# Vector-engine order of first-layer-norm and masking work in step 0 of the software-pipelined delta-rule block

A Trainium2 kernel in raw Bass, reviewed for correctness before it was run.

## The reference

~~~python
import numpy as np
import jax
import jax.numpy as jnp
def _softmax(x, axis=-1):
    return jax.nn.softmax(x, axis=axis)
def _gelu(x):
    return jax.nn.gelu(x, approximate=True)
def _silu(x):
    return jax.nn.silu(x)
def _sigmoid(x):
    return jax.nn.sigmoid(x)
def _layernorm(x, axis=-1, eps=1e-05):
    m = jnp.mean(x, axis=axis, keepdims=True)
    v = jnp.var(x, axis=axis, keepdims=True)
    return (x - m) / jnp.sqrt(v + eps)
def _scatter_add(tgt, idx, src, axis=0):
    return tgt.at[idx].add(src)
def _segment_sum(src, seg, n):
    return jax.ops.segment_sum(src, seg, n)
kernel_name = 'mk_seq_postln_d1_jaxref_r4_d46044'
def setup_inputs(seed: int=0):
    np.random.seed(seed)
    _w = jnp.asarray
    def _L0_attn_setup():
        import jax, jax.numpy as jnp
        import numpy as np
        B, N, D, H = (2, 512, 256, 8)
        HD = D // H
        EPS = 1e-06
        def _interleave(a, b):
            return jnp.stack([a, b], axis=2).reshape(a.shape[0], 2 * a.shape[1], a.shape[2], a.shape[3])
        def _l2norm(x):
            return x / jnp.sqrt(jnp.sum(x * x, axis=-1, keepdims=True) + EPS)
        def _dense_rnn(x, Wq, Wk, Wv, Wf1, Wf2, Wbeta, Wog1, Wog2, norm_w, Wo):
            b, n, d = x.shape
            q = jax.nn.silu(x @ Wq)
            k = jax.nn.silu(x @ Wk)
            v = jax.nn.silu(x @ Wv)
            f = x @ Wf1 @ Wf2
            log_f = jax.nn.log_sigmoid(f)
            beta = jax.nn.sigmoid(x @ Wbeta) * 2.0
            shp = (b, n, H, HD)
            q, k, v, log_f = (t.reshape(shp) for t in (q, k, v, log_f))
            k = _l2norm(k)
            k_ = -beta[..., None] * k
            zero = jnp.zeros(shp, x.dtype)
            gk = _interleave(log_f, zero)
            a = _interleave(k_ * jnp.exp(log_f), k_)
            bb = _interleave(k, k)
            kk = _interleave(zero, k)
            vv = _interleave(zero, v)
            qq = _interleave(zero, q)
            seq = tuple((jnp.moveaxis(t, 1, 0) for t in (gk, a, bb, kk, vv, qq)))
            S0 = jnp.zeros((b, H, HD, HD), x.dtype)
            def step(S, inp):
                g, a_t, b_t, k_t, v_t, q_t = inp
                bS = jnp.einsum('bhk,bhkv->bhv', b_t, S)
                S = jnp.exp(g)[..., None] * S + a_t[..., None] * bS[:, :, None, :] + k_t[..., None] * v_t[:, :, None, :]
                o = jnp.einsum('bhk,bhkv->bhv', q_t, S)
                return (S, o)
            _, o = jax.lax.scan(step, S0, seq)
            o = jnp.moveaxis(o, 0, 1)[:, 1::2]
            out = o.reshape(b, n, d)
            gate = x @ Wog1 @ Wog2
            y = out * jax.nn.sigmoid(gate)
            yh = y.reshape(b, n, H, HD)
            yh = yh / jnp.sqrt(jnp.mean(yh * yh, axis=-1, keepdims=True) + EPS)
            y = yh.reshape(b, n, d) * norm_w
            return y @ Wo
        key = jax.random.key(seed)
        ks = jax.random.split(key, 11)
        std = 0.02
        w = lambda k, shape: jax.random.normal(k, shape, dtype=jnp.float32) * std
        return {'x': jax.random.normal(ks[0], (B, N, D), dtype=jnp.float32), 'Wq': w(ks[1], (D, D)), 'Wk': w(ks[2], (D, D)), 'Wv': w(ks[3], (D, D)), 'Wf1': w(ks[4], (D, HD)), 'Wf2': w(ks[5], (HD, D)), 'Wbeta': w(ks[6], (D, H)), 'Wog1': w(ks[7], (D, HD)), 'Wog2': w(ks[8], (HD, D)), 'norm_w': jnp.ones((D,), dtype=jnp.float32), 'Wo': w(ks[9], (D, D))}
    _L0_attn_in = _L0_attn_setup()
    def _L0_ffn_setup():
        import jax, jax.numpy as jnp
        import numpy as np
        ALPHA = 1.0
        key = jax.random.key(seed)
        ks = jax.random.split(key, 7)
        B, S, IN, OUT = (8, 2048, 256, 256)
        RANK, DDIM, UDIM = (4, 100, 50)
        return {'hidden_states': jax.random.normal(ks[0], (B, S, IN), dtype=jnp.float32), 'W': jax.random.normal(ks[1], (OUT, IN), dtype=jnp.float32) * 0.02, 'b': jax.random.normal(ks[2], (OUT,), dtype=jnp.float32) * 0.02, 'lora_down': jax.random.normal(ks[3], (RANK, DDIM), dtype=jnp.float32) * 0.1, 'lora_up': jax.random.normal(ks[4], (UDIM, RANK), dtype=jnp.float32) * 0.1, 'down_aux': jax.random.normal(ks[5], (DDIM, IN), dtype=jnp.float32) * 0.03, 'up_aux': jax.random.normal(ks[6], (OUT, UDIM), dtype=jnp.float32) * 0.03}
    _L0_ffn_in = _L0_ffn_setup()
    _d = {'L0_attn_x': _L0_attn_in['x'], 'L0_attn_Wq': _L0_attn_in['Wq'], 'L0_attn_Wk': _L0_attn_in['Wk'], 'L0_attn_Wv': _L0_attn_in['Wv'], 'L0_attn_Wf1': _L0_attn_in['Wf1'], 'L0_attn_Wf2': _L0_attn_in['Wf2'], 'L0_attn_Wbeta': _L0_attn_in['Wbeta'], 'L0_attn_Wog1': _L0_attn_in['Wog1'], 'L0_attn_Wog2': _L0_attn_in['Wog2'], 'L0_attn_norm_w': _L0_attn_in['norm_w'], 'L0_attn_Wo': _L0_attn_in['Wo'], 'L0_ffn_W': _L0_ffn_in['W'], 'L0_ffn_b': _L0_ffn_in['b'], 'L0_ffn_lora_down': _L0_ffn_in['lora_down'], 'L0_ffn_lora_up': _L0_ffn_in['lora_up'], 'L0_ffn_down_aux': _L0_ffn_in['down_aux'], 'L0_ffn_up_aux': _L0_ffn_in['up_aux']}
    _x0 = _d['L0_attn_x']
    _d['L0_attn_x'] = jax.random.normal(jax.random.fold_in(jax.random.key(seed), 1), (32, 512, 256), dtype=_x0.dtype)
    del _x0
    return _d
def reference(L0_attn_x, L0_attn_Wq, L0_attn_Wk, L0_attn_Wv, L0_attn_Wf1, L0_attn_Wf2, L0_attn_Wbeta, L0_attn_Wog1, L0_attn_Wog2, L0_attn_norm_w, L0_attn_Wo, L0_ffn_W, L0_ffn_b, L0_ffn_lora_down, L0_ffn_lora_up, L0_ffn_down_aux, L0_ffn_up_aux):
    def _L0_attn_ref(x, Wq, Wk, Wv, Wf1, Wf2, Wbeta, Wog1, Wog2, norm_w, Wo):
        import jax, jax.numpy as jnp
        import numpy as np
        B, N, D, H = (2, 512, 256, 8)
        HD = D // H
        EPS = 1e-06
        def _interleave(a, b):
            return jnp.stack([a, b], axis=2).reshape(a.shape[0], 2 * a.shape[1], a.shape[2], a.shape[3])
        def _l2norm(x):
            return x / jnp.sqrt(jnp.sum(x * x, axis=-1, keepdims=True) + EPS)
        def _dense_rnn(x, Wq, Wk, Wv, Wf1, Wf2, Wbeta, Wog1, Wog2, norm_w, Wo):
            b, n, d = x.shape
            q = jax.nn.silu(x @ Wq)
            k = jax.nn.silu(x @ Wk)
            v = jax.nn.silu(x @ Wv)
            f = x @ Wf1 @ Wf2
            log_f = jax.nn.log_sigmoid(f)
            beta = jax.nn.sigmoid(x @ Wbeta) * 2.0
            shp = (b, n, H, HD)
            q, k, v, log_f = (t.reshape(shp) for t in (q, k, v, log_f))
            k = _l2norm(k)
            k_ = -beta[..., None] * k
            zero = jnp.zeros(shp, x.dtype)
            gk = _interleave(log_f, zero)
            a = _interleave(k_ * jnp.exp(log_f), k_)
            bb = _interleave(k, k)
            kk = _interleave(zero, k)
            vv = _interleave(zero, v)
            qq = _interleave(zero, q)
            seq = tuple((jnp.moveaxis(t, 1, 0) for t in (gk, a, bb, kk, vv, qq)))
            S0 = jnp.zeros((b, H, HD, HD), x.dtype)
            def step(S, inp):
                g, a_t, b_t, k_t, v_t, q_t = inp
                bS = jnp.einsum('bhk,bhkv->bhv', b_t, S)
                S = jnp.exp(g)[..., None] * S + a_t[..., None] * bS[:, :, None, :] + k_t[..., None] * v_t[:, :, None, :]
                o = jnp.einsum('bhk,bhkv->bhv', q_t, S)
                return (S, o)
            _, o = jax.lax.scan(step, S0, seq)
            o = jnp.moveaxis(o, 0, 1)[:, 1::2]
            out = o.reshape(b, n, d)
            gate = x @ Wog1 @ Wog2
            y = out * jax.nn.sigmoid(gate)
            yh = y.reshape(b, n, H, HD)
            yh = yh / jnp.sqrt(jnp.mean(yh * yh, axis=-1, keepdims=True) + EPS)
            y = yh.reshape(b, n, d) * norm_w
            return y @ Wo
        return _dense_rnn(x, Wq, Wk, Wv, Wf1, Wf2, Wbeta, Wog1, Wog2, norm_w, Wo)
    def _L0_ffn_ref(hidden_states, W, b, lora_down, lora_up, down_aux, up_aux):
        import jax, jax.numpy as jnp
        import numpy as np
        ALPHA = 1.0
        lilora_weight = up_aux @ (lora_up @ (lora_down @ down_aux))
        base = jnp.einsum('bsi,oi->bso', hidden_states, W) + b
        delta = jnp.einsum('bsi,oi->bso', hidden_states, lilora_weight)
        return base + ALPHA * delta
    x = L0_attn_x
    x = _layernorm(x + _L0_attn_ref(x, L0_attn_Wq, L0_attn_Wk, L0_attn_Wv, L0_attn_Wf1, L0_attn_Wf2, L0_attn_Wbeta, L0_attn_Wog1, L0_attn_Wog2, L0_attn_norm_w, L0_attn_Wo), axis=-1)
    x = _layernorm(x + _L0_ffn_ref(x, L0_ffn_W, L0_ffn_b, L0_ffn_lora_down, L0_ffn_lora_up, L0_ffn_down_aux, L0_ffn_up_aux), axis=-1)
    return x
_drawn_inputs = setup_inputs
def setup_inputs(seed=0):
    import zlib
    import numpy as np
    out = dict(_drawn_inputs(seed))
    spreads = {'L0_attn_norm_w': (1.0, 0.2)}
    factors = {'L0_attn_Wf1': 8.0,
     'L0_attn_Wf2': 8.0,
     'L0_attn_Wbeta': 8.0,
     'L0_attn_Wog1': 8.0,
     'L0_attn_Wog2': 8.0,
     'L0_ffn_b': 2.921,
     'L0_ffn_lora_down': 2.957,
     'L0_ffn_lora_up': 3.34,
     'L0_ffn_down_aux': 3.099,
     'L0_ffn_up_aux': 3.086}
    for name, (base, spread) in spreads.items():
        noise = np.random.default_rng([zlib.crc32(name.encode()), seed]).standard_normal(out[name].shape)
        drawn = base * np.exp(spread * noise) if base else spread * noise
        out[name] = jnp.asarray(drawn.astype(out[name].dtype))
    for name, factor in factors.items():
        out[name] = (out[name] * factor).astype(out[name].dtype)
    return out
~~~

## The kernel before

This version deadlocked:

~~~text
DeadlockException: Deadlock detected!
simulate(): machine quiescent with 55 timeline(s) still parked — deadlock:
  core 0 I-1358: parked on SemWait { wait: SyncWait { sync_type: semaphore, id: 110, ant_name: Some("ht_filled"), wait_mode: sem_ge_imm, wait_value: Some(1), wait_reg: None }, receive_overhead_ns: 35 }
  core 0 I-1359: parked on DeviceAcquire { device: Engine { engine: Pool, component: WAIT_STAGE }, role: OTHER, parts: DeviceParts { mask: 65535, mode: 0 } }
  core 0 I-1361: parked on DeviceAcquire { device: Engine { engine: Pool, component: WAIT_STAGE }, role: OTHER, parts: DeviceParts { mask: 65535, mode: 0 } }
  core 0 I-1362: parked on DeviceAcquire { device: Engine { engine: Pool, component: WAIT_STAGE }, role: OTHER, parts: DeviceParts { mask: 65535, mode: 0 } }
  core 0 I-1365: parked on DeviceAcquire { device: Engine { engine: Pool, component: WAIT_STAGE }, role: OTHER, parts: DeviceParts { mask: 65535, mode: 0 } }
  core 0 I-282: parked on SemWait { wait: SyncWait { sync_type: semaphore, id: 164, ant_name: Some("p2_filled"), wait_mode: sem_ge_imm, wait_value: Some(18), wait_reg: None }, receive_overhead_ns: 0 }
  core 0 I-3042: parked on DeviceAcquire { device: Engine { engine: PE, component: WAIT_STAGE }, role: OTHER, parts: DeviceParts { mask: 65535, mode: 0 } }
[cut]
~~~

Parts that the change does not touch are left out, as marked.

~~~python
from contextlib import ExitStack
import numpy as np
import concourse.bass as bass
from concourse import mybir
ALU = mybir.AluOpType
ACT = mybir.ActivationFunctionType
F32 = mybir.dt.float32
I32 = mybir.dt.int32
P = 128
H, HD = 8, 32
D = H * HD
HF = D // P
HPH = P // HD
GB = 2
PAIRS = 16
SEG = 16
TB = 8
STEPS = 2
ROWS = TB * STEPS
RQ = ROWS + TB
BANK = 512
L2_EPS = 1e-6
RMS_EPS = 1e-6
LN_EPS = 1e-5
MAX_FALL = 2.0 ** 24
C_IDENT = 0
C_HEADS = C_IDENT + P
C_MINUS = C_HEADS + P
C_TAKE = C_MINUS + HD
C_EYE = C_TAKE + GB
C_EPS = C_EYE + ROWS * ROWS
C_LOAD = C_EPS + 5
C_EXPAND = C_LOAD
C_END = C_EXPAND + D
M_END = GB * TB
# ... lines 36 to 58 left out
def delta_block(nc, x, xt, wq, wk, wv, wf1, wf2, wbeta, wog1, wog2, norm_w, wo, ffn_wt, ffn_b,
                lora_down_t, lora_up_t, down_aux, up_aux_t, const_f, const_i, const_keep, out):
    G, TOK, _ = x.shape
    NT = PAIRS * SEG
    LEN = SEG // TB
    QI = 4
    QC = PAIRS // QI
    CH = LEN * QC
    CT = QI * HF
    TILES = CH * CT
    BLK = GB * PAIRS * LEN
    assert LEN == 2 and CH == 8 and TOK == GB * NT == BANK and GB * ROWS == HD and TILES * GB == P
    TT = TOK // P
    KT = D // P
    SLOTS = TB + 1
    SMALL = 2 * HD + H
    UQ, V = GB * RQ, GB * TB
    UQV = HF * (UQ + V)
    PAIR = 2
    NPAIR = CH // PAIR
    RANK, DD = lora_down_t.shape[1], lora_down_t.shape[0]
    UD = up_aux_t.shape[0]
    STAGES = {"v": (1, HF), "gate": (1, HF), "small": (2, 1), "ht": (-2, TT // 2), "k": (2, HF), "ff": (-2, TT // 2),
              "q": (2, HF), "beta": (2, HF), "f": (2, HF), "yss": (-1, HF), "kss": (2, HF), "nt": (1, 4),
              "wo": (-1, TT // 2), "tt": (1, 4)}
    PER_BANK = {s: GB if s == "nt" else 1 for s in STAGES}
    FILLS = [(s, i) for s in ("v", "small", "gate", "ht", "k", "ff", "q", "beta", "f", "nt", "yss", "kss", "wo", "tt")
             for i in range(STAGES[s][1])]
    RING = 3
    while len(FILLS) % RING:
        FILLS.append(None)
    AT = {f: n for n, f in enumerate(FILLS) if f}
    FIRST, LAST = 3, G - 3
    assert (LAST - FIRST) % 2 == 0
    with ExitStack() as ctx:
        def sb(name, shape, dt=F32):
            return ctx.enter_context(nc.sbuf_tensor(name, shape, dt))
        def signal(name, each, primed=0):
            made = Signal(ctx.enter_context(nc.semaphore(name)), each, primed)
# ... lines 98 to 165 left out
        psum = [ctx.enter_context(nc.psum_tensor(f"bank{i}", [P, BANK], F32)) for i in range(8)]
# ... lines 167 to 230 left out
        N_SET_UP = 12
# ... lines 232 to 632 left out
        def _(act):
# ... lines 634 to 684 left out
            def iteration(j, c):
                front, next_one, back, out_of = there(j + 2), there(j + 1), there(j - 1), there(j - 2)
                def scan_part(n):
                    if there(j) and not (isinstance(j, int) and j * CH + n == 0) or (there(j - 1) and n < 1):
# ... lines 689 to 696 left out
                query(0)
                if next_one:
                    low_part(j + 1, 0)
                if out_of:
                    spread(j - 2, 0)
                act.preload_act_table(ACT.Silu)
                if next_one:
                    for f in range(HF):
                        act.wait_ge(filled["v"].handle, filled["v"].at(j + 1, f + 1))
# ... lines 706 to 710 left out
                query(1)
                if next_one:
                    low_part(j + 1, 1)
                if front:
                    act.wait_ge(filled["small"].handle, filled["small"].at(j + 2, 1))
                    if next_one:
                        act.wait_ge(filled["gate"].handle, filled["gate"].at(j + 1, HF))
                    act.activation(small[0:SMALL, :], bank("small", 0)[0:SMALL, :],
                                   ACT.Copy).then_inc(drained["small"].handle, 1)
                if next_one:
                    if there(j - 1):
                        act.wait_ge(y_ready.handle, y_ready.at(j - 1, 1))
# ... lines 723 to 725 left out
                                       scale=0.5).then_inc(drained["gate"].handle, 1)
                if out_of:
                    for i in range(TT // 2):
                        act.wait_ge(filled["ht"].handle, filled["ht"].at(j - 2, i + 1))
                        act.activation(h_col[:, :, 2 * i * P:2 * (i + 1) * P],
                                       bank("ht", i)[:, :].rearrange("p (a t) -> p a t", a=KT),
                                       ACT.Copy).then_inc(drained["ht"].handle, 1)
                scan_part(2)
                query(2)
                if next_one:
                    low_part(j + 1, 2)
                if front:
                    for f in range(HF):
                        act.wait_ge(filled["k"].handle, filled["k"].at(j + 2, f + 1))
                        act.activation(k_col[:, f, :], bank("k", f)[:, :], ACT.Silu).then_inc(drained["k"].handle, 1)
                    act.wait_ge(drained["k"].handle, drained["k"].at(j + 2, HF))
                    act.activation(ss_col[:, :, :], k_col[:, :, :], ACT.Square).then_inc(k_squared.handle, 1)
                if back:
                    act.wait_ge(y_ready.handle, y_ready.at(j - 1, 1))
                    act.activation(r_col[:, :, :], y_col[:, :, :], ACT.Square).then_inc(y_squared.handle, 1)
                scan_part(3)
                query(3)
                if next_one:
                    low_part(j + 1, 3)
                if front:
                    for f in range(HF):
                        act.wait_ge(filled["q"].handle, filled["q"].at(j + 2, f + 1))
                        act.activation(q_col[:, f, :], bank("q", f)[:, :], ACT.Silu).then_inc(drained["q"].handle, 1)
                    for f in range(HF):
                        act.wait_ge(filled["beta"].handle, filled["beta"].at(j + 2, f + 1))
                        act.activation(kb_col[:, f, :], bank("beta", f)[:, :], ACT.Tanh,
                                       scale=0.5).then_inc(drained["beta"].handle, 1)
                act.preload_act_table_set("natural_log_exp_and_others")
                scan_part(4)
                query(4)
                if out_of:
                    spread(j - 2, 1)
                if front:
                    for f in range(HF):
                        act.wait_ge(filled["f"].handle, filled["f"].at(j + 2, f + 1))
                        act.activation(dd[:, f, :, 1:SLOTS], bank("f", f)[:, :].rearrange("p (n t) -> p n t", t=TB),
                                       ACT.Exp, scale=-1.0).then_inc(drained["f"].handle, 1)
                if next_one:
                    act.activation(inv[:, :, :, :], cf[:, C_EYE:C_EYE + ROWS * ROWS].rearrange(
                        "p (i j) -> p i j", i=ROWS).unsqueeze(2).to_broadcast([P, ROWS, HPH, ROWS]),
                                   ACT.Copy).then_inc(inv_set.handle, 1)
                    if out_of:
                        act.wait_ge(filled["ff"].handle, filled["ff"].at(j - 2, TT // 2))
                    for k in range(4):
                        act.wait_ge(filled["nt"].handle, filled["nt"].at(j + 1, k + 1))
                        src = bank("nt", k)[:, :].rearrange("p (i h b j) -> p i h b j", i=4, h=HPH, b=GB)
                        for b in range(GB):
                            half = slice(b * TILES, (b + 1) * TILES)
                            act.activation(low[half, 4 * k:4 * k + 4, :, :], src[half, :, :, b, :], ACT.Copy,
                                           scale=-1.0).then_inc(drained["nt"].handle, 1)
                scan_part(5)
                query(5)
                if out_of:
                    normalise(j - 2, 1, h_row)
                if front:
                    act.wait_ge(e_floored.handle, e_floored.at(j + 2, 1))
                    act.activation(dd[:, :, :, 1:SLOTS], dd[:, :, :, 1:SLOTS], ACT.Ln,
                                   bias=one).then_inc(f_logged.handle, 1)
                if back:
                    for f in range(HF):
                        act.wait_ge(filled["yss"].handle, filled["yss"].at(j - 1, f + 1))
                        act.activation(r_col[:, f, :], bank("yss", f)[:, :], ACT.Ln, scale=0.25 / HD,
                                       bias=eps_rms).then_inc(drained["yss"].handle, 1)
                    act.wait_ge(drained["yss"].handle, drained["yss"].at(j - 1, HF))
                    act.activation(r_col[:, :, :], r_col[:, :, :], ACT.Exp, scale=-0.5,
                                   bias=half_log).then_inc(yr_ready.handle, 1)
                if front:
                    for f in range(HF):
                        act.wait_ge(filled["kss"].handle, filled["kss"].at(j + 2, f + 1))
                        act.activation(ss_col[:, f, :], bank("kss", f)[:, :], ACT.Ln,
                                       bias=eps_l2).then_inc(drained["kss"].handle, 1)
                    act.wait_ge(drained["kss"].handle, drained["kss"].at(j + 2, HF))
                    act.activation(ss_col[:, :, :], ss_col[:, :, :], ACT.Exp, scale=-0.5).then_inc(r_ready.handle, 1)
                scan_part(6)
                query(6)
                if front:
                    act.wait_ge(centred.handle, centred.at(j + 2, 1))
                    act.activation(em[:, :, :, :], ep[:, :, :, :], ACT.Exp).then_inc(em_ready.handle, 1)
                    act.wait_ge(em_ready.handle, em_ready.at(j + 2, 1))
                    act.activation(ep[:, :, :, :], ep[:, :, :, :], ACT.Exp, scale=-1.0).then_inc(ep_ready.handle, 1)
                scan_part(7)
                query(7)
                if next_one:
                    act.wait_ge(solve_step.handle, solve_step.at(j + 1, 2 * (ROWS - 1)))
                    for b in range(GB):
                        half = slice(b * TILES, (b + 1) * TILES)
                        act.activation(both[half, :, :, b, :], inv[half, :, :, :], ACT.Copy).then_inc(inv_spread.handle, 1)
            for j in range(-2, FIRST):
                iteration(j, j % 2)
            with act.Fori(0, (LAST - FIRST) // 2) as p:
                for c in range(2):
                    iteration(p * 2 + (FIRST + c), (FIRST + c) % 2)
            for j in range(LAST, G + 2):
                iteration(j, j % 2)
        @block.vector
        def _(dve):
            until = dve.alloc_register("until")
            dve.wait_ge(weights_in.handle, n_weights)
            dve.wait_ge(lora_step.handle, 1)
            dve.tensor_copy(lora_a, psum[5][0:RANK, 0:D]).then_inc(lora_copied.handle, 1)
            dve.wait_ge(lora_step.handle, 2)
            dve.tensor_copy(lora_b, psum[6][0:UD, 0:D]).then_inc(lora_copied.handle, 1)
            dve.wait_ge(lora_step.handle, 2 + KT)
            for a in range(KT):
                dve.tensor_tensor(w_ffn[:, a, :], w_ffn[:, a, :], psum[7][:, a * D:(a + 1) * D],
                                  ALU.add).then_inc(lora_copied.handle, 1)
            dve.wait_ge(set_up.handle, N_SET_UP)
            outputs = o_col[:, :, :].rearrange("p f (b q n t) -> p q f b n t", b=GB, q=PAIRS, n=LEN)
            def update(j, c, n):
                m, own = (n - 2, c) if n >= 2 else (CH + n - 2, 1 - c)
                g = j if n >= 2 else j - 1
                qc, blk = m % QC, m // QC
                mine = state[:, qc, :, :, :]
                dve.wait_ge(p3_filled.handle, p3_filled.at(j, n + 1))
                if m == 0 and there(g - 1):
                    dve.wait_ge(y_ready.handle, y_ready.at(g - 1, 1))
                dve.wait_ge(qs_copied.handle, qs_copied.at(g, m + 1))
                for f in range(HF):
                    dst = outputs[:, qc * QI:(qc + 1) * QI, f, :, blk, :]
                    src = o_bank.rearrange("p (q f) (b t) -> p q f b t", f=HF, b=GB)[:, :, f, :, :]
                    more = qs[m % 4][:, :, :, :].rearrange("p (q f) b t -> p q f b t", f=HF)[:, :, f, :, :]
                    last = dve.tensor_tensor(dst, more, src, ALU.subtract)
                last.then_inc(o_added.handle, 1)
                dve.tensor_tensor(moved[:, :, :, :], mine, ds_bank, ALU.add).then_inc(s_added.handle, 1)
                if not (isinstance(g, int) and g == G - 1 and blk == 1):
                    if m == 0:
                        dve.wait_ge(edge_ready.handle, edge_ready.at(g, HF))
                    if m == QC:
                        dve.wait_ge(edge_ready.handle, edge_ready.at(g + 1, HF))
                    dve.wait_ge(s_added.handle, s_added.at(g, m + 1))
                    decay = edge[own][:, blk, qc * QI:(qc + 1) * QI, :, :].rearrange("p q f b -> p (q f b)")
                    dve.tensor_tensor(mine.rearrange("p m b v -> p (m b) v"),
                                      moved[:, :, :, :].rearrange("p m b v -> p (m b) v"),
                                      decay.unsqueeze(2).to_broadcast([P, CT * GB, HD]),
                                      ALU.mult).then_inc(state_ready.handle, 1)
            def turn_right_sides(j, n):
                dve.wait_ge(p1_filled.handle, p1_filled.at(j, n + 1))
                dve.wait_ge(p2_filled.handle, p2_filled.at(j, n + 1))
                dve.transpose(x_now[:, :, :], p1_bank[:, :, :, 0:ROWS]).then_inc(x_turned.handle, 1)
            def mask_pair(g, c, k):
                for i in reversed(range(PAIR)):
                    if i:
                        made = held(dve, until, a_filled.at(g, k + 1))
                        dve.wait_ge(set_up.handle, N_SET_UP)
                        dve.wait_ge(a_filled.handle, made)
                    else:
                        made = held(dve, until, low_copied.at(g, PAIR * k + 1))
                        dve.wait_ge(set_up.handle, N_SET_UP)
                        dve.wait_ge(low_copied.handle, made)
                    src = a_banks[i][:, :, :, ROWS:RQ]
                    dve.copy_predicated(chunk(aq[c], PAIR * k + i).rearrange("p m (b t) -> p m b t", b=GB),
                                        ci[:, :].rearrange("p (b t) -> p b t", b=GB).unsqueeze(1).to_broadcast(
                                            list(src.shape)), src).then_inc(aq_masked.handle, 1)
            def moments(g, ln, src):
                for t in range(TT):
                    dve.bn_stats(stats[:, ln, t, :], src[:, t, :]).then_inc(stats_ready[ln].handle, 1)
                made = held(dve, until, stats_ready[ln].at(g, TT))
                dve.wait_ge(set_up.handle, N_SET_UP)
                dve.wait_ge(stats_ready[ln].handle, made)
                for t in range(TT):
                    dve.bn_aggr(mean_var[:, ln, t, :], stats[:, ln, t, :]).then_inc(mean_ready[ln].handle, 1)
            def offsets(g, ln):
                dve.wait_ge(rstd_ready[ln].handle, rstd_ready[ln].at(g, 1))
                dve.scalar_tensor_tensor(shift[:, ln, :], mean_var[:, ln, :, 0], -1.0, rstd[:, ln, :], ALU.mult,
                                         ALU.mult).then_inc(shift_ready[ln].handle, 1)
            def solve(g, lo, hi):
                for p in range(lo, hi):
                    below, width = ROWS - 1 - p, p + 1
                    size = [P, below, HPH, width]
                    step = prod[:, p % 2, 0:below * HPH * width].rearrange("p (r k c) -> p r k c", r=below, c=width)
                    if p > 0:
                        dve.wait_ge(solve_step.handle, solve_step.at(g, 2 * p))
                    dve.tensor_tensor(step, low[:, p + 1:ROWS, :, p:p + 1].to_broadcast(size),
                                      inv[:, p:p + 1, :, 0:width].to_broadcast(size),
                                      ALU.mult).then_inc(solve_step.handle, 1)
                    dve.wait_ge(solve_step.handle, solve_step.at(g, 2 * p + 1))
                    dve.tensor_tensor(inv[:, p + 1:ROWS, :, 0:width], inv[:, p + 1:ROWS, :, 0:width], step,
                                      ALU.add).then_inc(solve_step.handle, 1)
            def iteration(j, c):
                front, next_one, back, out_of = there(j + 2), there(j + 1), there(j - 1), there(j - 2)
                def scan_part(n):
                    if there(j) and not (isinstance(j, int) and j * CH + n < 2) or (there(j - 1) and n < 2):
                        update(j, c, n)
                def turn_part(n):
                    if there(j):
                        turn_right_sides(j, n)
                if next_one:
                    for f in range(HF):
                        last = dve.tensor_tensor(by_token(uq_of(uqv[1 - c], f), RQ, slice(ROWS, RQ)),
                                                 tokens_of(q_col[:, f, :]), slots_of(ep, f, 1), ALU.mult)
                    last.then_inc(q_ready.handle, 1)
                scan_part(0)
                if out_of:
                    moments(j - 2, 0, x_row)
                turn_part(0)
                if out_of:
                    offsets(j - 2, 0)
                if next_one:
                    mask_pair(j + 1, 1 - c, 0)
                scan_part(1)
                if back:
                    dve.wait_ge(o_added.handle, o_added.at(j - 1, CH))
                    dve.wait_ge(drained["gate"].handle, drained["gate"].at(j - 1, HF))
                    dve.scalar_tensor_tensor(y_col[:, :, :], gate[1 - c][:, :, :], 1.0, o_col[:, :, :], ALU.add,
                                             ALU.mult).then_inc(y_ready.handle, 1)
                turn_part(1)
                if next_one:
                    mask_pair(j + 1, 1 - c, 1)
                scan_part(2)
                turn_part(2)
                if next_one:
                    mask_pair(j + 1, 1 - c, 2)
                    for i in range(2):
                        some = slice(i * TILES // 2, (i + 1) * TILES // 2)
                        last = dve.transpose(w_row[1 - c][:, some, :], w_col[:, some, :])
                    last.then_inc(w_turned.handle, 1)
                if out_of:
                    dve.wait_ge(bias_added.handle, bias_added.at(j - 2, TT))
                    for i in range(TT // 2):
                        dve.wait_ge(filled["ff"].handle, filled["ff"].at(j - 2, i + 1))
                        dve.tensor_tensor(h_row[:, 2 * i:2 * i + 2, :], h_row[:, 2 * i:2 * i + 2, :],
                                          bank("ff", i)[:, :].rearrange("p (t c) -> p t c", c=D),
                                          ALU.add).then_inc(drained["ff"].handle, 1)
                scan_part(3)
                turn_part(3)
                if next_one:
                    mask_pair(j + 1, 1 - c, 3)
                if out_of:
                    dve.wait_ge(drained["ff"].handle, drained["ff"].at(j - 2, TT // 2))
                    moments(j - 2, 1, h_row)
                scan_part(4)
                turn_part(4)
                if front:
                    dve.wait_ge(drained["f"].handle, drained["f"].at(j + 2, HF))
                    dve.tensor_scalar(dd[:, :, :, 1:SLOTS], dd[:, :, :, 1:SLOTS], MAX_FALL, None,
                                      ALU.min).then_inc(e_floored.handle, 1)
                if out_of:
                    offsets(j - 2, 1)
                scan_part(5)
                turn_part(5)
                if next_one:
                    dve.wait_ge(inv_set.handle, inv_set.at(j + 1, 1))
                    dve.wait_ge(drained["nt"].handle, drained["nt"].at(j + 1, 4 * GB))
                    solve(j + 1, 0, 3)
                if front:
                    flat = dd[:, :, :, :].rearrange("p f n s -> p (f n) s")
                    dve.wait_ge(f_logged.handle, f_logged.at(j + 2, 1))
                    for f in range(HF):
                        for i in range(2):
                            part = dd[:, f, i * BLK // 2:(i + 1) * BLK // 2, :].rearrange("p n s -> p (n s)")
                            dve.tensor_tensor_scan(part, carry[:, :, :].rearrange("p n s -> p (n s)"), part, 0.0,
                                                   ALU.mult, ALU.add).then_inc(summed.handle, 1)
                    dve.wait_ge(summed.handle, summed.at(j + 2, 2 * HF))
                    if there(j + 1):
                        dve.wait_ge(edge_ready.handle, edge_ready.at(j + 1, HF))
                        dve.wait_ge(tail_set.handle, tail_set.at(j + 1, 1))
                    dve.tensor_tensor(ep[:, :, :, :].rearrange("p f n s -> p (f n) s"), flat,
                                      flat[:, :, TB // 2:TB // 2 + 1].to_broadcast([P, HF * BLK, SLOTS]),
                                      ALU.subtract).then_inc(centred.handle, 1)
                scan_part(6)
                if back:
                    dve.wait_ge(yr_ready.handle, yr_ready.at(j - 1, 1))
                    for f in range(HF):
                        dve.scalar_tensor_tensor(y_col[:, f, :], y_col[:, f, :], norm_col[:, f:f + 1], r_col[:, f, :],
                                                 ALU.mult, ALU.mult).then_inc(y_normed.handle, 1)
                turn_part(6)
                if next_one:
                    solve(j + 1, 3, 9)
                scan_part(7)
                if back:
                    dve.wait_ge(x_row_in.handle, x_row_in.at(j - 1, 16))
                    for i in range(TT // 2):
                        dve.wait_ge(filled["wo"].handle, filled["wo"].at(j - 1, i + 1))
                        dve.tensor_tensor(x_row[:, 2 * i:2 * i + 2, :], x_row[:, 2 * i:2 * i + 2, :],
                                          bank("wo", i)[:, :].rearrange("p (t c) -> p t c", c=D),
                                          ALU.add).then_inc(drained["wo"].handle, 1)
                turn_part(7)
                if next_one:
                    solve(j + 1, 9, ROWS - 1)
                if front:
                    dve.wait_ge(r_ready.handle, r_ready.at(j + 2, 1))
                    dve.tensor_tensor(k_col[:, :, :], k_col[:, :, :], ss_col[:, :, :],
                                      ALU.mult).then_inc(k_normed.handle, 1)
                    dve.wait_ge(drained["beta"].handle, drained["beta"].at(j + 2, HF))
                    dve.wait_ge(k_normed.handle, k_normed.at(j + 2, 1))
                    dve.scalar_tensor_tensor(kb_col[:, :, :], kb_col[:, :, :], 1.0, k_col[:, :, :], ALU.add,
                                             ALU.mult).then_inc(kb_ready.handle, 1)
                    dve.wait_ge(em_ready.handle, em_ready.at(j + 2, 1))
                    for f in range(HF):
                        for s in range(STEPS):
                            last = dve.tensor_tensor(by_token(w_of(w_col, f), ROWS, slice(s, ROWS, STEPS)),
                                                     tokens_of(k_col[:, f, :]), slots_of(em, f, s), ALU.mult)
                    last.then_inc(w_ready.handle, 1)
                    dve.wait_ge(ep_ready.handle, ep_ready.at(j + 2, 1))
                    dve.wait_ge(kb_ready.handle, kb_ready.at(j + 2, 1))
                    if there(j):
                        dve.wait_ge(uqv_in.handle, uqv_in.at(j, 16 * CH))
                    for f in range(HF):
                        for s in range(STEPS):
                            last = dve.tensor_tensor(by_token(uq_of(uqv[c], f), RQ, slice(s, ROWS, STEPS)),
                                                     tokens_of(kb_col[:, f, :]), slots_of(ep, f, s), ALU.mult)
                    last.then_inc(u_ready.handle, 1)
            for j in range(-2, FIRST):
                iteration(j, j % 2)
            with dve.Fori(0, (LAST - FIRST) // 2) as p:
                for c in range(2):
                    iteration(p * 2 + (FIRST + c), (FIRST + c) % 2)
            for j in range(LAST, G + 2):
                iteration(j, j % 2)
_ARGS = ["x", "xt", "Wq", "Wk", "Wv", "Wf1", "Wf2", "Wbeta", "Wog1", "Wog2", "norm_w", "Wo", "ffn_wt", "ffn_b",
         "lora_down_t", "lora_up_t", "down_aux", "up_aux_t", "const_f", "const_i",
         "const_keep"]
def kernel(**inputs):
    import concourse.bacc as _bacc
    from concourse import mybir as _mybir
    from concourse.bass_utils import run_bass_kernel_spmd as _run
    a = {k: np.asarray(v) for k, v in inputs.items()}
    x = a["L0_attn_x"]
    batches, length, width = x.shape
    segments = length // SEG
    grid = (batches // (GB * PAIRS), GB * PAIRS, segments, SEG, width)
    grouped = x.reshape(grid).transpose(0, 2, 1, 3, 4).reshape(-1, GB * PAIRS * SEG, width)
    laid = {"x": grouped, "xt": grouped.reshape(-1, width).T,
            "ffn_wt": a["L0_ffn_W"].T, "ffn_b": a["L0_ffn_b"],
            "lora_down_t": a["L0_ffn_lora_down"].T, "lora_up_t": a["L0_ffn_lora_up"].T,
            "down_aux": a["L0_ffn_down_aux"], "up_aux_t": a["L0_ffn_up_aux"].T}
    for name in ("Wq", "Wk", "Wv", "Wf1", "Wf2", "Wbeta", "Wog1", "Wog2", "Wo"):
        laid[name] = a["L0_attn_" + name]
    laid["norm_w"] = a["L0_attn_norm_w"].reshape(HF, P).T
    laid["const_f"], laid["const_i"] = constants()
    laid["const_keep"] = np.broadcast_to((np.arange(len(grouped)) % segments != 0).astype(np.float32)[:, None],
                                         (len(grouped), P))
    nc = _bacc.Bacc("TRN2", target_bir_lowering=False, num_devices=1)
    arrays, args = {}, []
    for name in _ARGS:
        v = np.ascontiguousarray(laid[name])
        arrays[f"in_{name}_dram"] = v
        args.append(nc.dram_tensor(f"in_{name}_dram", v.shape, _mybir.dt.from_np(v.dtype), kind="ExternalInput").ap())
    args.append(nc.dram_tensor("out_0_dram", grouped.shape, _mybir.dt.from_np(x.dtype), kind="ExternalOutput").ap())
    delta_block(nc, *args)
    r = _run(nc, [arrays], core_ids=[0])
    o = np.asarray(r.results[0]["out_0_dram"]).reshape(grid[0], segments, GB * PAIRS, SEG, width)
    return o.transpose(0, 2, 1, 3, 4).reshape(x.shape)
~~~

## The change

The kernel pipelines 32 sequence segments. Iteration j runs the recurrence of segment j, prepares j+1 and j+2, and finishes the layer norms and feed-forward of j-2. The previous version stopped in iteration 2, the first in which the `out_of` work exists. The change places the vector engine's masking of the first chunk pair of segment j+1 ahead of the layer-norm offset computation of segment j-2, so that the vector engine follows the order in which the scalar engine does `low_part(j + 1, 0)` and then `spread(j - 2, 0)`.

~~~diff
--- before.py
+++ after.py
@@ -922,12 +922,12 @@
                 scan_part(0)
                 if out_of:
                     moments(j - 2, 0, x_row)
                 turn_part(0)
+                if next_one:
+                    mask_pair(j + 1, 1 - c, 0)
                 if out_of:
                     offsets(j - 2, 0)
-                if next_one:
-                    mask_pair(j + 1, 1 - c, 0)
                 scan_part(1)
                 if back:
                     dve.wait_ge(o_added.handle, o_added.at(j - 1, CH))
                     dve.wait_ge(drained["gate"].handle, drained["gate"].at(j - 1, HF))
~~~

## The check

The check is the build for the chip, then a run in the instruction-level simulator with its race detector on. The run must end, and the outputs must be finite and agree with the reference within bounds. The ways it can end:

A. it passes
B. a data race: two accesses to the same memory (SBUF, PSUM or DRAM) that nothing orders, a PSUM bank conflict among them
C. a semaphore race: a wait that different increments can meet, or an increment or clear that is not ordered with a wait and can change what the wait sees
D. deadlock or hang: instructions wait on each other for ever, whether the build finds the cycle, the simulator stops, or the run times out
E. NaN or inf turns up in an output or on the way
F. wrong values: finite, but they differ from the reference by more than the check allows
G. a read of memory that was never written or still holds another tile's data, or an access out of bounds
H. the build refuses the kernel: no space, an operand or instruction that the hardware rules do not allow, or a check of the builder such as low-precision accumulation
I. the chip stops the program with an error

## The review, before the run

**The old stop.** `ht_filled >= 1` belongs to segment 0, first needed in iteration 2. With `CH` = 8, `p2_filled >= 18` is segment 2, chunk 1. So the machine stopped around step 0 or 1 of j = 2, where `out_of` first holds.

In that step the scalar engine runs `low_part(j + 1, 0)` and then `spread(j - 2, 0)`. `mask_pair` takes bank 1 first on `a_filled`, then bank 0 after `low_copied.at(g, PAIR * k + 1)`. This implies that the hidden `low_part` copies bank 0 first and takes bank 1 only after the first `aq_masked`. The Trainium skill's PSUM page gives the reason: two engines must not access one bank and quadrant together.

The old vector order put `offsets(j - 2, 0)`, which waits on `rstd_ready` from `spread`, before `mask_pair`. That closes a ring: offsets, spread, low_part, mask_pair, offsets. The new order opens it, because `mask_pair` needs only PE's `a_filled` and the first half of `low_part`.

**Other ACT/DVE crossings at j >= 2.**
- `spread(j - 2, 0)` needs `moments(j - 2, 0, x_row)`, which still comes earlier.
- The gate needs `y_ready.at(j - 1, 1)`, made after `scan_part(1)`. DVE needs nothing later from ACT to get there.
- `ff` on DVE needs `ht` drained, which ACT does before `scan_part(2)`. In the three-bank ring `ff` 1 is fill 10 and follows fill 7, `k` 0. ACT drains that before `scan_part(3)`, the next step needing DVE past `ff`.
- `q` 1 is fill 12 and follows fill 9, `ff` 0. DVE drains that before `scan_part(3)`.
- `spread(j - 2, 1)` needs `moments(j - 2, 1, h_row)`, issued before DVE's `scan_part(4)`.
- DVE waits `drained["f"]` before `offsets(j - 2, 1)`. ACT does spread, then `f`, and reaches `normalise(j - 2, 1, h_row)` only later. This is monotone.
- `f_logged`, `yr_ready`, `em_ready` and `solve_step` do not involve the moved call, and iterations before 2 already ran their paths.

**Hazards of the move.**
- `aq[1 - c]` chunks 0 and 1 were last used for segment j-1. At step 0 only its chunks 6 and 7 are pending (`CH + n - 2`), so the write cannot meet a live read. The position after `scan_part(0)` and `turn_part(0)` is unchanged.
- The register `until` is rewritten by `held` in `moments` and then in `mask_pair`. `offsets` does not use it, so its value sequence is unchanged.
- `mean_var` is read by `offsets` after `rstd_ready`, which follows `mean_ready`. `shift` and `rstd` keep their handshakes.
- Increment counts are identical: two `aq_masked` per pair and one `shift_ready`. No wait value moves.
- Iterations with only one of the two conditions true issue the same sequence as before: j below 2, and the tail where `next_one` is false. With G = 32, iterations 3 to 28 run in `Fori` as 13 trips of two.
- Shapes, dtypes and arithmetic are untouched.

**Least trusted place.** The tensor and GpSimd streams are not shown. They place `ht`, the bias addition and `ff` among the `p1`/`p2`/`p3` steps, and none of the `ht`-to-store path has ever completed. Ring numbers require PE to issue step 1's `p1`, `p2`, `p3` and the second `a` pair before `ht`, since `ht` 0 follows `small` and `ht` 1 follows `gate` 0. The vector order also requires `ff` before anything that needs `x_turned` of step 3. The visible ACT and DVE orders agree with such a placement. A second wait cycle there, or a race on `h_row`, `h_col` or `x_row`, is the main remaining risk.

Chances: A 0.67, B 0.08, C 0.03, D 0.13, E 0.01, F 0.05, G 0.01, H 0.01, I 0.01.

Forecast: A

## The result

The version failed with a data race.

~~~text
RaceCondition: Single-core race (core 0)
WRITE(moved) without proper synchronization with prior op READ(moved) which is DVE instruction #3846, but this WRITE is only synchronized with DVE instructions through #3845.
Prior Instruction I-9300 : DVE TensorTensor wait:S[s_added]>=252 out=[dt.float32@state_set:[[2048, 128], [1, 512]]] in=[dt.float32@moved_set:[[512, 128], [1, 512]], dt.float32@edge1_set:[[128, 128], [1, 16], [0, 32]]] op=AluOpType.mult  update:S[state_ready]++1
Current Instruction I-9313 : DVE TensorTensor out=[dt.float32@moved_set:[[512, 128], [1, 512]]] in=[dt.float32@state_set+512:[[2048, 128], [1, 512]], dt.float32@bank2_set:[[512, 128], [1, 512]]] op=AluOpType.add  update:S[s_added]++1
~~~

## The repair

A later version passed the same check. Against the failing version:

~~~diff
--- before.py
+++ after.py
@@ -845,20 +845,25 @@
                 if m == 0 and there(g - 1):
                     dve.wait_ge(y_ready.handle, y_ready.at(g - 1, 1))
                 dve.wait_ge(qs_copied.handle, qs_copied.at(g, m + 1))
                 for f in range(HF):
                     dst = outputs[:, qc * QI:(qc + 1) * QI, f, :, blk, :]
                     src = o_bank.rearrange("p (q f) (b t) -> p q f b t", f=HF, b=GB)[:, :, f, :, :]
                     more = qs[m % 4][:, :, :, :].rearrange("p (q f) b t -> p q f b t", f=HF)[:, :, f, :, :]
                     last = dve.tensor_tensor(dst, more, src, ALU.subtract)
                 last.then_inc(o_added.handle, 1)
+                final = isinstance(g, int) and g == G - 1 and blk == 1
+                if isinstance(g, int) and not (final and m > QC):
+                    dve.wait_ge(state_ready.handle, state_ready.at(g, m))
+                if final and m > QC:
+                    dve.wait_ge(s_added.handle, s_added.at(g, m))
                 dve.tensor_tensor(moved[:, :, :, :], mine, ds_bank, ALU.add).then_inc(s_added.handle, 1)
-                if not (isinstance(g, int) and g == G - 1 and blk == 1):
+                if not final:
                     if m == 0:
                         dve.wait_ge(edge_ready.handle, edge_ready.at(g, HF))
                     if m == QC:
                         dve.wait_ge(edge_ready.handle, edge_ready.at(g + 1, HF))
                     dve.wait_ge(s_added.handle, s_added.at(g, m + 1))
                     decay = edge[own][:, blk, qc * QI:(qc + 1) * QI, :, :].rearrange("p q f b -> p (q f b)")
                     dve.tensor_tensor(mine.rearrange("p m b v -> p (m b) v"),
                                       moved[:, :, :, :].rearrange("p m b v -> p (m b) v"),
                                       decay.unsqueeze(2).to_broadcast([P, CT * GB, HD]),
@@ -915,18 +920,19 @@
                     if there(j):
                         turn_right_sides(j, n)
                 if next_one:
                     for f in range(HF):
                         last = dve.tensor_tensor(by_token(uq_of(uqv[1 - c], f), RQ, slice(ROWS, RQ)),
                                                  tokens_of(q_col[:, f, :]), slots_of(ep, f, 1), ALU.mult)
                     last.then_inc(q_ready.handle, 1)
                 scan_part(0)
                 if out_of:
+                    dve.wait_ge(drained["wo"].handle, drained["wo"].at(j - 2, TT // 2))
                     moments(j - 2, 0, x_row)
                 turn_part(0)
                 if next_one:
                     mask_pair(j + 1, 1 - c, 0)
                 if out_of:
                     offsets(j - 2, 0)
                 scan_part(1)
                 if back:
                     dve.wait_ge(o_added.handle, o_added.at(j - 1, CH))
~~~

## Which parts matter

Each of these was run through the same check:

- only the part of the repair at lines 854 to 855 (from `dve.tensor_tensor(moved[:, :, :, :], mine, ds_bank, ALU.add).then_inc(`) of the failing version: failed with a data race ("RaceCondition: Single-core race (core 0) / READ(x_row) without proper synchronization with prior op WRITE(x_row) which is DVE instruction #3883, but this READ is only synchronized with DVE instructions through #3882. / Prior Instruction I-9416 : DVE TensorTensor wait:S[wo_filled]>=61 out=[dt.float32@x_row_set:[[1024, 128], [1, 512]]] in=[dt.float32@x_row_set:[[1024, 128], [1, 512]], dt.float32@bank6_set:[[512, 128], [1, 512]]] op=AluOpType.add  update:S[wo_drained]++1")
- only the part of the repair at lines 924 to 924 (from `moments(j - 2, 0, x_row)`) of the failing version: failed with a data race, as before

## Why

The fault lies in `update`, which the change does not touch. `moved` is one buffer. Each chunk's add writes it (`dve.tensor_tensor(moved[:, :, :, :], mine, ds_bank, ALU.add)`). The chunk's multiply then reads it and increments `state_ready`. The multiply waits for the add through `s_added.at(g, m + 1)`. Nothing in `update` makes the next chunk's add wait for that multiply: no `state_ready` wait stands before it.

The trip can be counted out.
- I-9300 writes `state_set` at offset 0 and reads `edge1_set` at offset 0, so qc = 0 and blk = 0, which is m = 0, handled at n = 2. `own` is `c` there, so c = 1 and j is odd.
- I-9313 reads `state_set+512`, so it is m = 1 at n = 3.
- Thirteen records separate the two: two waits and a transpose in `turn_right_sides`, the `bias_added` wait, two pairs of `ff` wait and add, the `p3_filled` and `qs_copied` waits, two subtracts and the add. `mask_pair(j + 1, 1 - c, 2)` and the `w_row` transposes, which run whenever `next_one` holds, have no room.
- With 512/16 = 32 segments, the odd j that still scans but has no `next_one` is j = 31, so g = 31.

The message says the write is synchronised only through #3845. That is the add of m = 0, whose `s_added` the multiply #3846 waited for.

Neighbouring places in that iteration are covered by the engine waiting on its own later work. Between n = 0 and n = 1, `moments` waits on `stats_ready`. Before m = 0, `y_ready.at(g - 1, 1)` is awaited. Between n = 3 and n = 4, `stats_ready` is awaited again. Between n = 2 and n = 3 there is no such wait, and the vector code shows none between n = 4 and n = 5 or between n = 5 and n = 6 either.

The reordering of `mask_pair` and `offsets` did not create this. The earlier version stopped around iteration 2. This version got past that point and reached the pipeline's tail, where the latent gap is.

The repair has two parts, and both are needed. In `update`, `dve.wait_ge(state_ready.handle, state_ready.at(g, m))` orders the add after the previous chunk's multiply. In the last block, where no multiply follows, `s_added.at(g, m)` orders the repeated writes of `moved` among themselves. With this part alone the run moved on to a race on `x_row`.

That second race has the same mechanism. The `wo` add with `wo_filled>=61` (2·30 + 1, segment 30) runs in step 7 of j = 31, and `moments(30, 0, x_row)` reads `x_row` in j = 32. In earlier trips `solve(j + 1, 9, ROWS - 1)` stands after the adds and waits on its own `solve_step`. At j = 31 it is absent. The last cover is the new `s_added` wait of m = 6, which reaches the add of m = 5, the instruction just before the first `wo` add. The message agrees: it names #3883, synchronised through #3882. The wait on `drained["wo"].at(j - 2, TT // 2)` closes this gap. Alone, it leaves the `moved` race.

Both parts add real waits for completed work, so they order the accesses and do not merely hide them. `final` otherwise only names an existing condition.

The evidence leaves two things open. By plain count `s_added.at(31, 1)` would be 249, but the message shows 252, and `Signal` is left out. Nor is it shown which chain ordered `moved` in earlier trips: the new waits are emitted only for integer `g`, so the `Fori` trips pass without them.

## On a chip

Probably only the checker objects. The Trainium skill's page "VectorE: DVE Perf Modes" says a same-engine read-after-write without a semaphore can be stale, but that one intervening vector operation removed it. Here five vector instructions stand between the read and the write of `moved`, and several between the `wo` adds and `moments`; the page measures no write-after-read, so this rests on the page and the code, not on a chip run.

## The review in hindsight

The reading of the old ring held up: the run went from iteration 2 to j = 31.

The step that went wrong is the use made of "Iterations with only one of the two conditions true issue the same sequence as before: j below 2, and the tail where `next_one` is false." The sentence is true, but the review treated an unchanged sequence as a safe one. The tail had never been executed, because the earlier version stopped around j = 2.

Of the buffers, "Hazards of the move" covered only those near the moved call. `moved` is not mentioned, although `update` shows it whole: one buffer, a reader that increments `state_ready`, and a next writer that waits on nothing of the kind. The same function waits on `s_added` between two vector instructions, and `k_normed` is used likewise, so the code itself shows that same-engine order must be signalled. Walking j = 31 with the `next_one` and `front` blocks struck out would have shown no self-wait between n = 2 and n = 3, and none between the `wo` adds and the next `moments`.

The review did name "a race on `h_row`, `h_col` or `x_row`" as a remaining risk. `x_row` was indeed the second race, but it was tied to the streams not shown, while both accesses are in the vector code. B received 0.08.

## What to carry to other kernels

When a change only clears a deadlock, everything after the old stopping point is untested, so check it as new code. In a software pipeline, walk the last iterations with the absent blocks struck out: a wait in an optional block may be the only thing ordering a reused buffer. For each buffer reused on one engine, find the wait on the previous reader or writer, because program order on the vector engine does not count as ordering for the race detector.
